# A change to a kernel

A Trainium2 kernel in Tile for eight cores. Each change is traced through the code before it is run; then its result is given, and at the end why.

## The inputs

From the reference program:

~~~python
kernel_name = 'mk_seq_preln_d2_jaxref_r8_9f8cfd'
~~~

The reference program's inputs, by name, type and shape, before any split over the cores:

~~~text
L0_attn_x: bfloat16 [4, 512, 256]
L0_attn_q_kernel: bfloat16 [16, 256, 128]
L0_attn_kv_kernel: bfloat16 [2, 8, 256, 128]
L0_attn_out_kernel: bfloat16 [16, 128, 256]
L0_attn_q_norm_scale: bfloat16 [128]
L0_attn_k_norm_scale: bfloat16 [128]
L0_ffn_gate_w: bfloat16 [16, 256]
L0_ffn_w1: bfloat16 [16, 352, 256]
L0_ffn_w2: bfloat16 [16, 256, 176]
L0_ffn_shared_w1: bfloat16 [704, 256]
L0_ffn_shared_w2: bfloat16 [256, 352]
L1_attn_Wq: bfloat16 [256, 256]
L1_attn_Wk: bfloat16 [256, 256]
L1_attn_Wv: bfloat16 [256, 256]
L1_attn_Wo: bfloat16 [256, 256]
L1_attn_bo: bfloat16 [256]
L1_ffn_w1: bfloat16 [1024, 256]
L1_ffn_b1: bfloat16 [1024]
L1_ffn_w2: bfloat16 [256, 1024]
L1_ffn_b2: bfloat16 [256]
~~~

## The kernel

This version passes the check below. Parts that the changes do not touch are left out, as marked.

~~~python
import math
import ml_dtypes
import numpy as np
from concourse import bass, mybir
from concourse.libnrt import get_dma_mask_from_physical, logical_to_physical_core_id
BF, F16, F32, I32 = mybir.dt.bfloat16, mybir.dt.float16, mybir.dt.float32, mybir.dt.int32
ACT = mybir.ActivationFunctionType
ALU = mybir.AluOpType
AX = mybir.AxisListType
POOL = mybir.EngineType.Pool
ALL = [list(range(8))]
CORES = ("core_a", "core_b", "hbm")
ATTN_SCALE = 0.08838834764831845
SET_EXP, SET_LN_EXP, SET_GELU, SET_SILU = 0, 6, 10, 18
SUM_LO, SUM_HI = 1e-30, 1e30
def input_shard_spec():
    return {
        "L0_attn_x": (("core_a", "core_b"), None, None),
        "L0_attn_q_kernel": ("hbm", None, None),
        "L0_attn_kv_kernel": (None, "hbm", None, None),
        "L0_attn_out_kernel": ("hbm", None, None),
        "L0_ffn_w1": (CORES, None, None),
        "L0_ffn_w2": (CORES, None, None),
        "L1_ffn_w1": (CORES, None),
        "L1_ffn_w2": (None, CORES),
    }
def _const_tables():
    bf = ml_dtypes.bfloat16
    ident = np.eye(128, dtype=np.float32)
    blk = np.kron(np.eye(2), np.full((64, 64), 1.0 / 128.0)).astype(np.float32)
    p = np.arange(128)[:, None]
    c = np.arange(128)[None, :]
    masks = np.concatenate([(p <= c), (p > c)], axis=1).astype(np.float32)
    negm = np.where(masks > 0, 0.0, -1e30).astype(np.float32)
    frac = np.arange(0, 128, 2, dtype=np.float32) / 128
    ts = np.float32(10000.0) ** frac
    ang = (np.arange(512, dtype=np.float32)[None, :] / ts[:, None]).astype(np.float32)
    cos = np.concatenate([np.cos(ang)] * 2, axis=0)
    sin = np.concatenate([np.sin(ang)] * 2, axis=0)
    big = np.concatenate([ident, blk, masks, negm, negm], axis=1).astype(bf)
    big16 = np.concatenate([ident, cos, sin], axis=1).astype(np.float16)
    flat = np.full((8, 3, 128), 16, np.int64)
    for r in range(8):
        f = np.arange(352)
        flat[r].reshape(-1)[:352] = 2 * r + f // 176
    sel = np.zeros((17, 25, 128), np.float32)
    for k, row in enumerate(flat.reshape(24, 128)):
        sel[row, k, np.arange(128)] = 1.0
    sel[16, 24, :] = 1.0
    return big, big16, sel.reshape(17, 25 * 128).astype(bf)
def _peer(arm, rank):
    phys = logical_to_physical_core_id(arm.logical - arm.logical % 8 + rank)
    return dict(
        pid=phys % 8,
        routing_id=arm.pa.rid,
        dma_engine_mask=get_dma_mask_from_physical(arm.pa.phys, phys),
    )
def kernel(tc, ins, outs):
    nc = tc.nc
    ins = {k: v[:] for k, v in ins.items()}
    V, S, G, P, SY = nc.vector, nc.scalar, nc.gpsimd, nc.tensor, nc.sync
    with tc.high_priority():
        pid = nc.sync.partition_id()
        vhalf = nc.vector.partition_id() % 2
    half = pid % 2
    big_np, big16_np, sel_np = _const_tables()
    big_d = nc.inline_tensor(big_np, name="ktab")
    big16_d = nc.inline_tensor(big16_np, name="ktab16")
    sel_d = nc.inline_tensor(sel_np, name="ksel")
    import contextlib
    with contextlib.ExitStack() as st:
        cp = st.enter_context(tc.sbuf_pool(name="consts", bufs=1))
        def T(shape, dt, name):
            return cp.tile(shape, dt, name=name)
        sp = st.enter_context(tc.sbuf_pool(name="small", bufs=4))
        p0cm = tc.sbuf_pool(name="l0", bufs=1)
        l0p = p0cm.__enter__()
        def T0(shape, dt, name):
            return l0p.tile(shape, dt, name=name)
        def act_table(set_id):
            ld = mybir.InstLoadActFuncSet(name=nc.get_next_instruction_name(), act_func_set_id=set_id, ins=[], outs=[])
            return tc.keep_in_program_order(S.add_instruction(ld))
        act_table(SET_LN_EXP)
        xin = T0([128, 4, 256], BF, "xin")
        xd = ins["L0_attn_x"].rearrange("b t d -> (b t) d")
# ... lines 86 to 95 left out
        SY.dma_start(out=big16[:], in_=big16_d[:, :])
        ident16, cosT, sinT = big16[:, 0:128], big16[:, 128:640], big16[:, 640:1152]
        big = T([128, 1024], BF, "big")
        S.dma_start(out=big[:], in_=big_d[:, :])
        ident, blk, masks = big[:, 0:128], big[:, 128:256], big[:, 256:512]
        negm2 = big[:, 512:1024].rearrange("p (a b) -> p a b", a=2)
        wq = T0([128, 8, 2, 128], BF, "wq")
# ... lines 103 to 111 left out
        sw1 = ins["L0_ffn_shared_w1"].rearrange("(g i) h -> i g h", g=2)
        SY.dma_start(out=nat1[96:128, :, 2, :], in_=sw1[bass.ds(pid * 32, 32)])
        nat2 = T0([128, 2, 384], BF, "nat2")
        for e in range(2):
# ... lines 116 to 119 left out
        sw2 = ins["L0_ffn_shared_w2"].rearrange("(k p) i -> p k i", p=128)
        SY.dma_start(out=nat2[:, :, 352:384], in_=sw2[:, :, bass.ds(pid * 32, 32)])
        f1n = T0([128, 256], BF, "f1n")
        SY.dma_start(out=f1n[:], in_=ins["L1_ffn_w1"])
# ... lines 124 to 131 left out
        wo = T0([128, 8, 256], BF, "wo")
        SY.dma_start(out=wo[:], in_=ins["L0_attn_out_kernel"].rearrange("n h d -> h n d"))
        xown = T([128, 2, 256], BF, "xown")
        SY.dma_start(out=xown[:], in_=xd[bass.ds(half * 256, 256)].rearrange("(t p) d -> p t d", p=128))
        l1w = T([128, 4, 2, 256], BF, "l1w")
        for i, nm in enumerate(("L1_attn_Wq", "L1_attn_Wk", "L1_attn_Wv")):
            SY.dma_start(out=l1w[:, i], in_=ins[nm].rearrange("(p k) c -> p k c", k=2))
        SY.dma_start(out=l1w[:, 3], in_=ins["L1_attn_Wo"].rearrange("(k p) c -> p k c", p=128))
        sel = T([128, 25 * 128], BF, "sel")
        brow = T([128, 1024], BF, "brow")
        ones1 = T([128, 256], BF, "ones1")
        G.memset(ones1[:], 1.0)
        econst = T([128, 2, 16], F32, "econst")
        G.memset(econst[:], math.e)
        onesf = T([128, 128], F32, "onesf")
        G.memset(onesf[:], 1.0)
        epst = T([128, 4], F32, "epst")
        G.memset(epst[:, 0:1], 1e-5)
        G.memset(epst[:, 1:2], 1e-6)
        G.memset(epst[:, 2:3], math.log(ATTN_SCALE))
        gqf = T0([128, 2, 3], F32, "gqf")
        tabs = T0([128, 2, 4, 512], F16, "tabs")
        wpad = T([128, 2, 2, 16, 32], BF, "wpad")
        G.memset(wpad[:], 0.0)
        G.memset(brow[:], 0.0)
        G.memset(sel[:], 0.0)
        SY.dma_start(out=sel[0:17, :], in_=sel_d[:, :])
        SY.dma_start(out=brow[0:1, :], in_=ins["L1_ffn_b1"].unsqueeze(0))
        bob2 = T([128, 2, 256], BF, "bob2")
        SY.dma_start(out=bob2[:, 0, :], in_=ins["L1_attn_bo"].unsqueeze(0).to_broadcast([128, 256]))
        SY.dma_start(out=bob2[:, 1, :], in_=ins["L1_ffn_b2"].unsqueeze(0).to_broadcast([128, 256]))
        va = T([128, 4, 4, 129], F16, "va")
        G.memset(va[:, :, :, 128:129], 1.0)
        every = T([128, 8, 2822], BF, "every")
        slot = T0([128, 2822], BF, "slot")
        wc = T([128, 2, 2, 96], BF, "wc")
        w2c = T([128, 256], BF, "w2c")
        gT = T([128, 2, 16], BF, "gT")
        xnT = T0([128, 2, 512], F16, "xnT")
        qT = T0([128, 4, 2, 512], F16, "qT")
# ... lines 172 to 174 left out
        PT = T0([128, 4, 4, 2, 256], BF, "PT")
        enc = T0([128, 4, 8, 128], F16, "enc")
        rca = T([128, 32], F32, "rca")
        prec = T([128, 2, 256], F16, "prec")
        x1 = T([128, 2, 256], F32, "x1")
        x2 = T([128, 2, 256], F32, "x2")
        xlT = T([128, 2, 256], F16, "xlT")
        xpT = T([128, 2, 256], F16, "xpT")
        def layer_norm(src, ntile, dst, psum, tag, dstT, step=1):
            dT = dstT.rearrange("p k (t c) -> p k t c", c=128)
            for t0 in range(0, ntile, step):
                mv = sp.tile([128, step, 2], F32, name="mv", tag=f"mv{step}")
                for t in range(step):
                    bs = sp.tile([128, 6], F32, name="bs")
                    V.bn_stats(bs[:], src[:, t0 + t, :])
                    V.bn_aggr(mv[:, t, :], bs[:])
                rs = sp.tile([128, step], F32, name="rs", tag=f"rs{step}")
                S.activation(rs[:], mv[:, :, 1], ACT.Ln, bias=epst[:, 0:1])
                S.activation(rs[:], rs[:], ACT.Exp, scale=-0.5)
                for t in range(step):
                    V.tensor_scalar(dst[:, t0 + t, :], src[:, t0 + t, :], mv[:, t, 0:1], rs[:, t : t + 1], op0=ALU.subtract, op1=ALU.mult)
                pt = psum.tile([128, 2, step, 128], F16, name="lnT", tag=tag[(t0 // step) % len(tag)])
                for t in range(step):
                    for k in range(2):
                        P.transpose(pt[:, k, t, :], dst[:, t0 + t, k::2], ident16)
                V.tensor_copy(dT[:, :, t0 : t0 + step, :], pt[:])
        def unsafe_flag(rcp, n, psum, tag, bufs=1):
            ok = sp.tile([128, n], F32, name="ok", tag=f"ok{n}")
            V.tensor_scalar(ok[:], rcp, SUM_HI, None, op0=ALU.is_le)
            cnt = sp.tile([128, 1], F32, name="cnt")
            V.scalar_tensor_tensor(ok[:], rcp, SUM_LO, ok[:], op0=ALU.is_ge, op1=ALU.mult)
            V.tensor_reduce(cnt[:], ok[:], axis=AX.X, op=ALU.add)
            ps = psum.tile([1, 1], F32, name="flg", tag=tag, bufs=bufs)
            P.matmul(ps[:], lhsT=cnt[:], rhs=onesf[:, 0:1], start=True, stop=True)
            fl = sp.tile([1, 1], I32, name="fl")
            V.tensor_scalar(fl[:], ps[:], 128.0 * n - 0.5, None, op0=ALU.is_lt)
            return nc.values_load(fl[:], min_val=0, max_val=1)
        with tc.psum_pool(name="ps0", bufs=1, reuse_waits="tile") as ps0, tc.sbuf_pool(name="w0", bufs=2, reuse_waits="tile") as wp:
            def pt(shape, dt, tag, bufs=1):
                return ps0.tile(shape, dt, name=tag, tag=tag, bufs=bufs)
            xn = T0([128, 4, 256], F16, "xn")
            mv = T0([128, 4, 2], F32, "mv0")
            rs = T0([128, 4], F32, "rs0")
            wkr = T0([128, 2, 2, 2, 2, 64], BF, "wkr")
            wqr = T0([128, 4, 2, 2, 2, 64], BF, "wqr")
# ... lines 220 to 222 left out
            def first(key, shape, dt, bufs):
                if key not in tl:
                    tl[key] = wp.tile(shape, dt, name=key[0], bufs=bufs)
                return tl[key]
            def TB(e, i, c):
                col = (0, 1, 0, 2)[c]
                src = sinT if c >= 2 else cosT
                sc_ = gqf[:, i, (0, 1, 0, 2)[c] : (0, 1, 0, 2)[c] + 1]
                if e is S:
                    S.activation(tabs[:, i, c, :], src, ACT.Copy, scale=sc_)
                else:
                    e.tensor_scalar(tabs[:, i, c, :], src, sc_, None, op0=ALU.mult)
            def AR(e, n):
                for s in range(2):
                    if n < 2:
                        V.tensor_copy(wkr[:, n, s], wk[:, 2 * n : 2 * n + 2, :, 64 * s : 64 * s + 64].rearrange("p i k c -> p k i c"))
                    else:
                        n0 = 4 * ((n - 2) // 2) + n % 2
                        V.tensor_copy(wqr[:, n - 2, s], wq[:, n0 : n0 + 3 : 2, :, 64 * s : 64 * s + 64].rearrange("p i k c -> p k i c"))
            def PJ(e, n, s):
                w = wkr[:, n] if n < 2 else wqr[:, n - 2]
                if s == 0:
                    tl["pj", n] = pt([128, 2, 512], F32, "sc", 2)
                for k in range(2):
                    P.matmul(tl["pj", n][:, s, :], lhsT=w[:, s, k].rearrange("p i c -> p (i c)"), rhs=xnT[:, k, :], start=k == 0, stop=k == 1)
            def CP(e, n, s):
                S.copy(first(("qs", n), [128, 2, 512], F16, 4)[:, s, :], tl["pj", n][:, s, :])
            def SQ(e, n, s):
                qs, sq = tl["qs", n][:, s, :], first(("sq", n), [128, 2, 512], BF, 5)[:, s, :]
                if e is S:
                    S.activation(sq, qs, ACT.Square)
                else:
                    e.tensor_tensor(sq, qs, qs, op=ALU.mult)
            def rot(n):
                return (1, kT[:, n]) if n < 2 else (0, qT[:, n - 2])
            def RU(e, n):
                gi, dst = rot(n)
                V.tensor_tensor(dst, tl["qs", n][:], tabs[:, gi, 0:2, :], op=ALU.mult)
            def RW(e, n):
                gi, dst = rot(n)
                for s in range(2):
                    V.tensor_tensor(first(("w", n), [128, 2, 512], F16, 4)[:, 1 - s, :], tl["qs", n][:, s, :], tabs[:, gi, 2 + s, :], op=ALU.mult)
            def RA(e, n):
                gi, dst = rot(n)
                V.tensor_tensor(dst, dst, tl["w", n][:], op=ALU.add)
            def SSK(e, n):
                tl["ssk", n] = pt([128, 8], F32, "a", 4)
                for j in range(4):
                    for s in range(2):
                        P.matmul(tl["ssk", n][:, 2 * j : 2 * j + 2], lhsT=tl["sq", n][:, s, 128 * j : 128 * j + 128], rhs=blk[:, 0::64], start=s == 0, stop=s == 1)
            def RK(e, n):
                r = rk[:, 8 * n : 8 * n + 8]
                S.activation(r, tl["ssk", n][:], ACT.Ln, bias=epst[:, 1:2])
                S.activation(r, r, ACT.Exp, scale=-0.5, bias=epst[:, 2:3])
            def SS(e, n):
                tl["ss", n] = pt([128, 512], F32, "a", 4)
                for s in range(2):
                    P.matmul(tl["ss", n][:], lhsT=blk, rhs=tl["sq", n][:, s, :], start=s == 0, stop=s == 1)
            def LN(e, n):
                S.activation(tl["ss", n][:], tl["ss", n][:], ACT.Ln, bias=epst[:, 1:2])
            def EX(e, n):
                tl["r", n] = wp.tile([128, 512], F16, name="r", bufs=2)
                S.activation(tl["r", n][:], tl["ss", n][:], ACT.Exp, scale=-0.5)
            def QS(e, n):
                dst = qT[:, n - 2]
                V.tensor_tensor(dst, dst, tl["r", n][:].unsqueeze(1).to_broadcast([128, 2, 512]), op=ALU.mult)
            def VP(e, j):
                tl["v", j] = pt([128, 512], F32, "a", 4)
                for k in range(2):
                    P.matmul(tl["v", j][:], lhsT=xnT[:, k, 128 * j : 128 * j + 128], rhs=wv[:, :, k, :], start=k == 0, stop=k == 1)
            def VC(e, j):
                S.copy(va[:, j, :, 0:128], tl["v", j][:].rearrange("p (g h) -> p g h", g=4))
# ... lines 295 to 303 left out
            def WT(e, b):
                tl["wt", b] = pt([128, 8, 128], BF, "a", 4)
                for i, blck in enumerate(blocks[8 * b : 8 * b + 8]):
                    P.transpose(tl["wt", b][:, i, :], blck, ident)
            def WC(e, b):
                n = len(blocks[8 * b : 8 * b + 8])
                S.copy(slot[:, b * 1024 : b * 1024 + n * 128], tl["wt", b][:, 0:n, :].rearrange("p a b -> p (a b)"))
            def LW(e):
                tl["lw"] = tp = pt([128, 8, 128], BF, "a", 4)
                for g in range(2):
                    for k in range(2):
                        P.transpose(tp[:, g * 2 + k, 0:96], natc[0:96, g, k::2], ident[0:96, 0:96])
                for hh in range(2):
                    P.transpose(tp[0:96, 4 + hh, :], natc2[:, hh, :], ident)
                for k in range(2):
                    P.transpose(tp[:, 6 + k, 0:16], gwn[:, k::2], ident[0:16, 0:16])
            def LC(e):
                tp = tl["lw"]
                V.tensor_copy(wc[:].rearrange("p g k c -> p (g k) c"), tp[:, 0:4, 0:96])
                V.tensor_copy(w2c[0:96, :], tp[0:96, 4:6, :].rearrange("p a b -> p (a b)"))
                V.tensor_copy(gT[:], tp[:, 6:8, 0:16])
            def WS(e, c):
                if c == 0:
                    V.tensor_reduce(fa[:, 0:1], f1n[:], axis=AX.X, op=ALU.add, apply_absolute_value=True)
                    V.tensor_reduce(fa[:, 1:2], f2n[:], axis=AX.XY, op=ALU.add, apply_absolute_value=True)
                    return
                for c in range(3):
                    term = slot[:, 2816 + 2 * c : 2818 + 2 * c]
                    e.tensor_copy(term, fa[:])
                    if c < 2:
                        e.tensor_tensor(fa[:], fa[:], term, op=ALU.subtract)
            def BC(e):
                with tc.collective(replica_groups=ALL, shared_outs=[every[:]], sems=1) as cc:
                    (recv,) = cc.sems
                    inc = cc.remote_dma_broadcast_einops(every[:], slot[:], remote_sem=recv, repeat="R p f -> S p R f")
                    cc.wait_inc(recv, inc, acquire=[every[:]])
            def SC(e, kp, j):
                nq = 256 if j < 3 else 128
                tl["sc", kp, j] = sc = pt([128, 2, 2, 256], F32, "sc", 2)
                for h in range(2):
                    for s in range(2):
                        for i in range(2):
                            b = slice(64 * i, 64 * i + 64)
                            P.matmul(sc[:, i, h, 0:nq], lhsT=kT[b, kp, s, 128 * j : 128 * j + 128], rhs=qT[b, 2 * kp + h, s, 128 * j : 128 * j + nq], start=s == 0, stop=s == 1)
            def XP(e, kp, j, i):
                nq = 256 if j < 3 else 128
                S.activation(PT[:, 2 * kp + i, j, :, 0:nq], tl["sc", kp, j][:, i, :, 0:nq], ACT.Exp, scale=rk[:, kp * 8 + j * 2 + i : kp * 8 + j * 2 + i + 1])
            def MK(e, kp, j, i):
                nq = 256 if j < 3 else 128
                pt_ = PT[:, 2 * kp + i, j, :, 0:nq]
                e.tensor_tensor(pt_, pt_, masks[:, 0:nq].unsqueeze(1).to_broadcast([128, 2, nq]), op=ALU.mult)
            def PV(e, kp, t, i):
                g = 2 * kp + i
                js = [j for j in (t - 1, t) if j >= 0]
                tl["o", t, g] = o = pt([128, 2, 129], F32, "a", 4)
                for h in range(2):
                    for j in js:
                        P.matmul(o[:, h, :], lhsT=PT[:, g, j, h, (t - j) * 128 : (t - j) * 128 + 128], rhs=va[:, j, g, :], start=j == js[0], stop=j == js[-1])
            def RC(e, kp, t, i):
                g = 2 * kp + i
                V.reciprocal(rca[:, t * 8 + 2 * g : t * 8 + 2 * g + 2], tl["o", t, g][:, :, 128])
            def EN(e, kp, t, i):
                g = 2 * kp + i
                rc = rca[:, t * 8 + 2 * g : t * 8 + 2 * g + 2]
                V.tensor_tensor(enc[:, t, 2 * g : 2 * g + 2, :], tl["o", t, g][:, :, 0:128], rc.unsqueeze(2).to_broadcast([128, 2, 128]), op=ALU.mult)
            def ET(e, a, t):
                tl["et", a, t] = pt([128, 4, 128], F16, "a", 4)
                for n in range(4):
                    P.transpose(tl["et", a, t][:, n, :], enc[:, t, 4 * a + n, :], ident16)
            def EC(e, a, t):
                (S.copy if e is S else V.tensor_copy)(enc[:, t, 4 * a : 4 * a + 4], tl["et", a, t][:])
            def OP(e, a, t):
                if a == 0:
                    ops = tl["op", t] = pt([128, 256], F32, "a", 4)
                    ops = ops[:]
                else:
                    if t == 0:
                        tl["ops"] = pt([128, 4, 256], F32, "sc", 2)
                    ops = tl["ops"][:, t, :]
                for n in range(4 * a, 4 * a + 4):
                    P.matmul(ops, lhsT=enc[:, t, n, :], rhs=wo[:, n, :], start=n == 4 * a, stop=n == 4 * a + 3)
            def OC(e, t):
                (S.copy if e is S else V.tensor_copy)(partA[:, t, :], tl["op", t][:])
            def X0(e):
                V.tensor_tensor(x1[:], partA[:, bass.ds(vhalf * 2, 2), :], xown[:], op=ALU.add)
            def FL(e, c):
                if c == 0:
                    ok = sp.tile([128, 32], F32, name="ok")
                    V.tensor_scalar(ok[:], rca[:], SUM_HI, None, op0=ALU.is_le)
                    tl["cnt"] = sp.tile([128, 1], F32, name="cnt")
                    V.scalar_tensor_tensor(ok[:], rca[:], SUM_LO, ok[:], op0=ALU.is_ge, op1=ALU.mult)
                    V.tensor_reduce(tl["cnt"][:], ok[:], axis=AX.X, op=ALU.add)
                elif c == 1:
                    tl["fl"] = pt([1, 1], F32, "a", 4)
                    P.matmul(tl["fl"][:], lhsT=tl["cnt"][:], rhs=onesf[:, 0:1], start=True, stop=True)
                else:
                    tl["flag"] = sp.tile([1, 1], I32, name="fl")
                    V.tensor_scalar(tl["flag"][:], tl["fl"][:], 128.0 * 32 - 0.5, None, op0=ALU.is_lt)
            def SD(e):
                V.tensor_tensor(send[:], partA[:, bass.ds((1 - vhalf) * 2, 2), :], tl["ops"][:, bass.ds((1 - vhalf) * 2, 2), :], op=ALU.add)
            fns = dict(TB=TB, AR=AR, PJ=PJ, CP=CP, SQ=SQ, RU=RU, RW=RW, RA=RA, SSK=SSK, RK=RK, SS=SS, LN=LN, EX=EX, QS=QS, VP=VP, VC=VC, WT=WT)
            fns.update(WC=WC, LW=LW, LC=LC, WS=WS, BC=BC, SC=SC, XP=XP, MK=MK, PV=PV, RC=RC, EN=EN, ET=ET, EC=EC, OP=OP, OC=OC, X0=X0, FL=FL, SD=SD)
# ... lines 406 to 431 left out
            with tc.manual_schedule(engines={mybir.EngineType.PE, mybir.EngineType.Activation, mybir.EngineType.DVE}):
                def stats(t):
                    bs = sp.tile([128, 6], F32, name="bs")
                    V.bn_stats(bs[:], xin[:, t, :])
                    return bs
                def rsqrt(t):
                    S.activation(rs[:, t : t + 2], mv[:, t : t + 2, 1], ACT.Ln, bias=epst[:, 0:1])
                    S.activation(rs[:, t : t + 2], rs[:, t : t + 2], ACT.Exp, scale=-0.5)
                def apply(t):
                    V.tensor_scalar(xn[:, t, :], xin[:, t, :], mv[:, t, 0:1], rs[:, t : t + 1], op0=ALU.subtract, op1=ALU.mult)
                def turn(t0):
                    ps = pt([128, 2, 2, 128], F16, "a", 4)
                    for t in range(2):
                        for k in range(2):
                            P.transpose(ps[:, k, t, :], xn[:, t0 + t, k::2], ident16)
                    return ps
                warm = pt([128, 2, 512], F32, "sc", 2)
                def keep_warm(n):
                    for i in range(n):
                        P.matmul(warm[:, 0, 0:256], lhsT=ones1[:, 0:128], rhs=ones1[:], start=True, stop=True)
                keep_warm(14)
                b = [stats(0), stats(1)]
                V.bn_aggr(mv[:, 0, :], b[0][:])
                V.bn_aggr(mv[:, 1, :], b[1][:])
                rsqrt(0)
                b += [stats(2), stats(3)]
                V.bn_aggr(mv[:, 2, :], b[2][:])
                V.bn_aggr(mv[:, 3, :], b[3][:])
                rsqrt(2)
                apply(0)
                apply(1)
                for hb in range(2):
                    V.tensor_copy(gqf[64 * hb : 64 * hb + 64, :, 0:2], gq[:])
                xt = xnT[:].rearrange("p k (t c) -> p k t c", c=128)
                tr0 = turn(0)
                apply(2)
                apply(3)
                V.tensor_scalar(gqf[:, :, 2], gqf[:, :, 1], -1.0, None, op0=ALU.mult)
                keep_warm(2)
                tr2 = turn(2)
                V.tensor_copy(xt[:, :, 0:2, :], tr0[:])
                AR(V, first_pair)
                V.tensor_copy(xt[:, :, 2:4, :], tr2[:])
                keep_warm(2)
                engine = dict(S=S, V=V, G=G, P=P)
                for task in order:
                    name, eng = task.split(":")
                    name, *arg = name.split(",")
                    if name != "AR" or int(arg[0]) != first_pair:
                        fns[name](engine[eng], *map(int, arg))
                flag = nc.values_load(tl["flag"][:], min_val=0, max_val=1)
                V.tensor_tensor(x1[:], x1[:], tl["ops"][:, bass.ds(vhalf * 2, 2), :], op=ALU.add)
            with tc.If(flag != 0):
                identf = T0([128, 128], F32, "identf")
                V.tensor_copy(identf[:], ident)
                kf = kT[:].rearrange("p g s t -> p (g s t)")
                qf = qT[:].rearrange("p n s t -> p (n s t)")
                vf = va[:].rearrange("p j g h -> p j (g h)")
                ef = enc[:].rearrange("p t n h -> p t (n h)")
                with tc.For_i(0, 2, 1) as kp:
                    kk = xn[:].rearrange("p t d -> p (t d)").rearrange("p (s t) -> p s t", s=2)
                    V.tensor_copy(kk.rearrange("p s t -> p (s t)"), kf[:, bass.ds(kp * 1024, 1024)])
                    with tc.For_i(0, 2, 1) as h:
                        qq = xin[:].bitcast(F16).rearrange("p t d -> p (t d)").rearrange("p (s t) -> p s t", s=2)
                        V.tensor_copy(qq.rearrange("p s t -> p (s t)"), qf[:, bass.ds(kp * 2048 + h * 1024, 1024)])
                        for i in range(2):
                            b = slice(64 * i, 64 * i + 64)
                            for t in range(4):
                                js = [j for j in (t - 1, t) if j >= 0]
                                n_ = len(js)
                                sm = wp.tile([128, 2, 128], F32, name="sm", bufs=1)
                                for c, j in enumerate(js):
                                    m0 = (t - j) * 128
                                    sc = pt([128, 128], F32, "a", 4)
                                    for s in range(2):
                                        P.matmul(sc[:], lhsT=kk[b, s, 128 * j : 128 * j + 128], rhs=qq[b, s, 128 * t : 128 * t + 128], start=s == 0, stop=s == 1)
                                    ssb = wp.tile([128, 128], F32, name="ssb", bufs=1)
                                    V.scalar_tensor_tensor(ssb[:], sc[:], rk[:, bass.ds(kp * 8 + (j * 2 + i), 1)], masks[:, m0 : m0 + 128], op0=ALU.mult, op1=ALU.mult)
                                    V.tensor_tensor(ssb[:], ssb[:], negm2[:, 0, m0 : m0 + 128], op=ALU.add)
                                    st_ = pt([128, 128], F32, "a", 4)
                                    P.transpose(st_[:], ssb[:], identf[:])
                                    V.tensor_copy(sm[:, c, :], st_[:])
                                mx = sp.tile([128, 1], F32, name="mx")
                                V.tensor_reduce(mx[:], sm[:, 0:n_, :], axis=AX.XY, op=ALU.max, negate=True)
                                pb = wp.tile([128, 2, 128], BF, name="pb", bufs=1)
                                S.activation(pb[:, 0:n_, :], sm[:, 0:n_, :], ACT.Exp, bias=mx[:])
                                o = pt([128, 129], F32, "sc", 2)
                                for c, j in enumerate(js):
                                    st_ = pt([128, 128], BF, "a", 4)
                                    P.transpose(st_[:], pb[:, c, :], ident)
                                    pj = wp.tile([128, 128], BF, name="pj", bufs=1)
                                    V.tensor_copy(pj[:], st_[:])
                                    P.matmul(o[:], lhsT=pj[:], rhs=vf[:, j, bass.ds(kp * 258 + 129 * i, 129)], start=c == 0, stop=c == n_ - 1)
                                rr = sp.tile([128, 1], F32, name="rr")
                                V.reciprocal(rr[:], o[:, 128:129])
                                V.tensor_scalar(ef[:, t, bass.ds(kp * 512 + h * 128 + 256 * i, 128)], o[:, 0:128], rr[:], None, op0=ALU.mult)
                part = wq[:, 0:4].bitcast(F16).rearrange("p n k h -> p n (k h)")
                encs = wk[:].bitcast(F16).rearrange("p n k h -> p (n k) h")
                eff = enc[:].rearrange("p t n h -> p (t n h)")
                pf = part.rearrange("p t d -> p (t d)")
                with tc.For_i(0, 4, 1) as t:
                    et = pt([128, 8, 128], F16, "a", 4)
                    for n in range(8):
                        P.transpose(et[:, n, :], eff[:, bass.ds(t * 1024 + 128 * n, 128)], ident16)
                    V.tensor_copy(encs, et[:])
                    ops = pt([128, 256], F32, "a", 4)
                    for n in range(8):
                        P.matmul(ops[:], lhsT=encs[:, n, :], rhs=wo[:, n, :], start=n == 0, stop=n == 7)
                    V.tensor_copy(pf[:, bass.ds(t * 256, 256)], ops[:])
                po = part.rearrange("p t d -> p (t d)")
                V.tensor_copy(send[:].rearrange("p t d -> p (t d)"), po[:, bass.ds((1 - vhalf) * 512, 512)])
                V.tensor_tensor(x1[:], part[:, bass.ds(vhalf * 2, 2), :], xown[:], op=ALU.add)
        for i in range(2):
            G.tensor_copy(wpad[:, i, :, :, 0:16], l1w[:, i].rearrange("p k (n c) -> p k n c", c=16))
        def pair_exchange(dst, src_of, stream):
            with tc.collective(replica_groups=ALL, shared_outs=[dst[:]], sems=1, stream=stream) as cc:
                (recv,) = cc.sems
                for arm in tc.SwitchCoreId(n=128, engines=[POOL]):
                    rank = arm.logical % 8
                    to = _peer(arm, rank ^ 1)
                    cc.remote_dma(dst[:], src_of(rank), remote_sem=recv, **to)
                    cc.wait_inc(recv, bin(to["dma_engine_mask"]).count("1"), acquire=[dst[:]])
        pair_exchange(prec, lambda rank: send[:], "x0")
        p0cm.__exit__(None, None, None)
        with tc.psum_pool(name="ps1", bufs=1, reuse_waits="tile") as ps1, tc.sbuf_pool(name="w1", bufs=3, reuse_waits="tile") as wp:
            def pt(shape, dt, tag, bufs=1):
                return ps1.tile(shape, dt, name=tag, tag=tag, bufs=bufs)
            xm = T([128, 2, 256], F16, "xm")
            xmT = T([128, 2, 256], F16, "xmT")
            for t in range(2):
                V.tensor_tensor(x1[:, t, :], x1[:, t, :], prec[:, t, :], op=ALU.add)
            layer_norm(x1, 2, xm, ps1, ("misc", "y0"), xmT[:])
            act_table(SET_SILU)
            lg = pt([128, 2, 16], F32, "misc")
            for t in range(2):
                for k in range(2):
                    P.matmul(lg[:, t, :], lhsT=xmT[:, k, 128 * t : 128 * t + 128], rhs=gT[:, k, :], start=k == 0, stop=k == 1)
            comb = T([128, 2, 17], BF, "comb")
            G.memset(comb[:, :, 16:17], 1.0)
            combT = T([128, 256], BF, "combT")
            G.memset(combT[:], 0.0)
            lgs = T([128, 2, 16], F32, "lgs")
            V.tensor_copy(lgs[:], lg[:])
            m8 = T([128, 2, 8], F32, "m8")
            ex = T([128, 2, 16], F32, "ex")
            sm = T([128, 2], F32, "esum")
            for t in range(2):
                V.max(m8[:, t, :], lgs[:, t, :])
            V.tensor_tensor(ex[:], lgs[:], m8[:, :, 0:1].to_broadcast([128, 2, 16]), op=ALU.subtract)
            G.tensor_tensor(ex[:], econst[:], ex[:], op=ALU.pow)
            V.tensor_reduce(sm[:], ex[:], axis=AX.X, op=ALU.add)
            V.reciprocal(sm[:], sm[:])
            for t in range(2):
                V.scalar_tensor_tensor(ex[:, t, :], lgs[:, t, :], m8[:, t, 5:6], ex[:, t, :], op0=ALU.is_ge, op1=ALU.mult)
                V.tensor_scalar(comb[:, t, 0:16], ex[:, t, :], sm[:, t : t + 1], None, op0=ALU.mult)
                ct = pt([17, 128], BF, "misc")
                P.transpose(ct[:], comb[:, t, :], ident)
                V.tensor_copy(combT[0:17, 128 * t : 128 * t + 128], ct[:])
            y = [pt([128, 256], F32, f"y{t}") for t in range(2)]
            for i in range(25):
                r, j = divmod(i, 3)
                n = 128 if i < 24 else 96
                gu = pt([128, 2, 256], F32, "gu", 3)
                for g in range(2):
                    for k in range(2):
                        if i < 24:
                            c0 = ((j * 2 + g) * 2 + k) * 128
                            w = every[:, r, c0 : c0 + 128]
                        else:
                            w = wc[:, g, k, :]
                        P.matmul(gu[0:n, g, :], lhsT=w, rhs=xmT[:, k, :], start=k == 0, stop=k == 1)
                cb = pt([128, 256], F32, "cb", 2)
                P.matmul(cb[0:n], lhsT=sel[:, 128 * i : 128 * i + n], rhs=combT[:], start=True, stop=True)
                sg = wp.tile([128, 256], BF, name="sg")
                S.activation(sg[0:n], gu[0:n, 0, :], ACT.Silu)
                hh = wp.tile([128, 256], BF, name="hh")
                V.tensor_tensor(hh[0:n], gu[0:n, 1, :], sg[0:n], op=ALU.mult)
                ac = wp.tile([128, 256], BF, name="ac")
                V.tensor_tensor(ac[0:n], cb[0:n], hh[0:n], op=ALU.mult)
                w2 = every[:, r, 1536 + 256 * j : 1792 + 256 * j] if i < 24 else w2c[0:96, :]
                for t in range(2):
                    P.matmul(y[t][:], lhsT=ac[0:n, 128 * t : 128 * t + 128], rhs=w2, start=i == 0, stop=i == 24)
            act_table(SET_LN_EXP)
            for t in range(2):
                V.tensor_tensor(x2[:, t, :], x1[:, t, :], y[t][:], op=ALU.add)
        p2 = st.enter_context(tc.sbuf_pool(name="l1", bufs=1, reuse_waits="tile"))
        def T2(shape, dt, name):
            return p2.tile(shape, dt, name=name)
        x3 = T2([128, 2, 256], F32, "x3")
        x2b = T2([128, 2, 256], F32, "x2b")
        x3b = T2([128, 2, 256], F32, "x3b")
        v1a = T2([128, 4, 16, 17], F16, "v1a")
        G.memset(v1a[:, :, :, 16:17], 1.0)
        fq = T2([128, 2, 8, 256], BF, "fq")
        gath = T2([128, 8, 2, 256], BF, "gath")
        G.memset(gath[:], 0.0)
        fneg = T2([128, 2, 8, 256], BF, "fneg")
        thr = T([128, 2, 2], F32, "thr")
        with tc.psum_pool(name="ps2", bufs=1, reuse_waits="tile") as ps2, tc.sbuf_pool(name="w2", bufs=3, reuse_waits="tile") as wp:
            def pt(shape, dt, tag, bufs=1):
                return ps2.tile(shape, dt, name=tag, tag=tag, bufs=bufs)
            xl = T([128, 2, 256], F16, "xl")
            with tc.high_priority():
                layer_norm(x2, 2, xl, ps2, ("o0", "o1"), xlT[:])
            pair_exchange(xpT, lambda rank: xlT[:], "x1")
            q1T = T2([128, 4, 256], F16, "q1T")
            k1T = T2([128, 4, 512], F16, "k1T")
            npj = [0]
            def pj_bank():
                npj[0] += 1
                return pt([128, 2, 256], F32, f"o{npj[0] % 2}")
            def project(i, h, src, dst, copy):
                ps = pj_bank()
                for a in range(2):
                    for k in range(2):
                        P.matmul(ps[:, a, :], lhsT=wpad[:, i, k, 8 * h + 4 * a : 8 * h + 4 * a + 4, :], rhs=src[:, k, :], start=k == 0, stop=k == 1)
                return copy(dst[:, 2 * h : 2 * h + 2, :], ps[:])
            def values(s, src):
                ps = pj_bank()
                for t in range(2):
                    for k in range(2):
                        P.matmul(ps[:, t, :], lhsT=src[:, k, 128 * t : 128 * t + 128], rhs=l1w[:, 2, k, :], start=k == 0, stop=k == 1)
                V.tensor_copy(v1a[:, 2 * s : 2 * s + 2, :, 0:16], ps[:].rearrange("p t (n c) -> p t n c", c=16))
# ... lines 655 to 659 left out
            def probs(hp, c):
                hg, i0 = divmod(2 * hp, 4)
                sc = pt([128, 2, 2, 256], F32, "sc", 3)
                for jj in range(2):
                    for a in range(2):
                        b0 = 32 * (i0 + a)
                        jt = 2 * c + jj
                        P.matmul(sc[:, a, jj, :], lhsT=k1T[b0 : b0 + 32, hg, 128 * jt : 128 * jt + 128], rhs=q1T[b0 : b0 + 32, hg, :], start=True, stop=True)
                pe = wp.tile([128, 2, 2, 256], BF, name="pe", bufs=8)
                S.activation(pe[:], sc[:], ACT.Exp, scale=0.25)
                pts[hp, c] = pe
            def weighted(hp):
                for a in range(2):
                    n = 2 * hp + a
                    for t in range(2):
                        for jt in range(4):
                            P.matmul(ob[t][:, n, :], lhsT=pts[hp, jt // 2][:, a, jt % 2, 128 * t : 128 * t + 128], rhs=v1a[:, jt, n, :], start=jt == 0, stop=jt == 3)
            AHEAD = 4
# ... lines 678 to 686 left out
            project(1, 1, xpT, k1T[:, :, 256:512], V.tensor_copy)
            ob = [None, None]
            for t in range(2):
                ob[t] = pt([128, 16, 17], F32, f"o{t}")
            for hp in range(8):
# ... lines 692 to 695 left out
                if hp == 0:
                    fsum = sp.tile([128, 2], F32, name="fsum")
                    V.tensor_reduce(fsum[:], every[:, :, 2816:2822].rearrange("p r (c i) -> p i r c", i=2), axis=AX.XY, op=ALU.add)
                    fs = pt([128, 4, 256], F32, "sc", 3)
                    P.matmul(fs[:, 0, 0:2], lhsT=onesf[:], rhs=fsum[:], start=True, stop=True)
                    V.tensor_scalar(thr[:, :, 0], fs[:, 0, 0:2], 1.0 / 262144.0, 1e-8, op0=ALU.mult, op1=ALU.max)
                    V.tensor_scalar(thr[:, :, 1], thr[:, :, 0], -0.5, None, op0=ALU.mult)
                    V.tensor_scalar(thr[:, :, 0], thr[:, :, 0], 0.5, None, op0=ALU.mult)
                    for i in range(2):
                        src = every[:, :, 2304 + 256 * i : 2560 + 256 * i]
                        V.tensor_scalar(fneg[:, i], src, thr[:, i, 1:2], None, op0=ALU.is_lt)
                        V.tensor_scalar(fq[:, i], src, thr[:, i, 0:1], None, op0=ALU.is_gt)
                        V.tensor_tensor(fq[:, i], fq[:, i], fneg[:, i], op=ALU.subtract)
                    for t in range(2):
                        V.tensor_tensor(x2b[:, t, :], x2[:, t, :], bob2[:, 0, :], op=ALU.add)
            o1T = T2([128, 2, 2, 128], F16, "o1T")
            xf = T2([128, 2, 256], F16, "xf")
# ... lines 713 to 715 left out
            def normalise():
                for t in range(2):
                    V.reciprocal(rc1[:, t, :], ob[t][:, :, 16])
                    V.tensor_tensor(o1[:, t], ob[t][:, :, 0:16], rc1[:, t, :].unsqueeze(2).to_broadcast([128, 16, 16]), op=ALU.mult)
            def finish(t):
                tp = pt([128, 2, 128], F16, f"o{t}")
                for k in range(2):
                    P.transpose(tp[:, k, :], o1[:, t].rearrange("p n c -> p (n c)")[:, 128 * k : 128 * k + 128], ident16)
                V.tensor_copy(o1T[:, :, t, :], tp[:])
                ps = pt([128, 256], F32, f"o{t}")
                for k in range(2):
                    P.matmul(ps[:], lhsT=o1T[:, k, t, :], rhs=l1w[:, 3, k, :], start=k == 0, stop=k == 1)
                V.tensor_tensor(x3[:, t, :], x2b[:, t, :], ps[:], op=ALU.add)
                layer_norm(x3[:, t : t + 1, :], 1, xf[:, t : t + 1, :], ps2, (f"o{t}",), xfT[:, :, 128 * t : 128 * t + 128])
                G.tensor_tensor(x3b[:, t, :], x3[:, t, :], bob2[:, 1, :], op=ALU.add)
# ... lines 731 to 743 left out
            def tail():
                for t in range(2):
                    finish(t)
                for t in range(2):
                    ffn(t)
# ... lines 749 to 751 left out
            with tc.If(flag1 != 0):
# ... lines 753 to 756 left out
                with tc.For_i(0, 4, 1) as hg:
                    qk = wp.tile([128, 768], F16, name="qk", bufs=1)
                    V.tensor_copy(qk[:, 0:256], qf[:, bass.ds(hg * 256, 256)])
                    V.tensor_copy(qk[:, 256:768], kf[:, bass.ds(hg * 512, 512)])
                    for i in range(4):
                        for t in range(2):
# ... lines 763 to 765 left out
                            mx = sp.tile([128, 1], F32, name="mx")
                            V.tensor_reduce(mx[:], sf, axis=AX.X, op=ALU.max)
                            V.tensor_scalar(mx[:], mx[:], -0.25, None, op0=ALU.mult)
                            pb = wp.tile([128, 512], BF, name="pb1", bufs=1)
# ... lines 770 to 773 left out
                            pj = wp.tile([128, 4, 128], BF, name="pj1", bufs=1)
# ... lines 775 to 778 left out
                            rr = sp.tile([128, 1], F32, name="rr")
# ... lines 780 to 797 left out
        S.dma_start(out=od[:, 0], in_=outb[:])
        SY.dma_start(out=od[:, 1:8], in_=gath[:, 1:8])
~~~

## The check

Each version is built for the chip and then run in the instruction-level simulator with its race detector on. The run must end, and the outputs must be finite and agree with the reference within bounds. A version can fail by a data race, a semaphore race, a deadlock, NaN or inf, wrong values, a read of memory that it has not written, or a refusal by the build. The simulator fills memory that was never written with NaN and refuses most reads of bytes that still belong to an earlier tile. Tile gives a tile its slot at its first write; tiles of one tag take their slots in the order in which the code first writes them, while other ready work may be reordered; a deadlock over slots is found when the kernel is built.

## Change 1, to the kernel above

~~~diff
--- before.py
+++ after.py
@@ -59,9 +59,7 @@
     nc = tc.nc
     ins = {k: v[:] for k, v in ins.items()}
     V, S, G, P, SY = nc.vector, nc.scalar, nc.gpsimd, nc.tensor, nc.sync
-    with tc.high_priority():
-        pid = nc.sync.partition_id()
-        vhalf = nc.vector.partition_id() % 2
+    pid = nc.sync.partition_id()
     half = pid % 2
     big_np, big16_np, sel_np = _const_tables()
     big_d = nc.inline_tensor(big_np, name="ktab")
@@ -141,8 +139,6 @@
         brow = T([128, 1024], BF, "brow")
         ones1 = T([128, 256], BF, "ones1")
         G.memset(ones1[:], 1.0)
-        econst = T([128, 2, 16], F32, "econst")
-        G.memset(econst[:], math.e)
         onesf = T([128, 128], F32, "onesf")
         G.memset(onesf[:], 1.0)
         epst = T([128, 4], F32, "epst")
@@ -445,6 +441,7 @@
                         for k in range(2):
                             P.transpose(ps[:, k, t, :], xn[:, t0 + t, k::2], ident16)
                     return ps
+                vhalf = V.partition_id() % 2
                 warm = pt([128, 2, 512], F32, "sc", 2)
                 def keep_warm(n):
                     for i in range(n):
@@ -480,7 +477,7 @@
                     if name != "AR" or int(arg[0]) != first_pair:
                         fns[name](engine[eng], *map(int, arg))
                 flag = nc.values_load(tl["flag"][:], min_val=0, max_val=1)
-                V.tensor_tensor(x1[:], x1[:], tl["ops"][:, bass.ds(vhalf * 2, 2), :], op=ALU.add)
+                ops4 = tl["ops"]
             with tc.If(flag != 0):
                 identf = T0([128, 128], F32, "identf")
                 V.tensor_copy(identf[:], ident)
@@ -541,6 +538,8 @@
                 po = part.rearrange("p t d -> p (t d)")
                 V.tensor_copy(send[:].rearrange("p t d -> p (t d)"), po[:, bass.ds((1 - vhalf) * 512, 512)])
                 V.tensor_tensor(x1[:], part[:, bass.ds(vhalf * 2, 2), :], xown[:], op=ALU.add)
+                V.memset(ops4[:], 0.0)
+            V.tensor_tensor(x1[:], x1[:], ops4[:, bass.ds(vhalf * 2, 2), :], op=ALU.add)
         for i in range(2):
             G.tensor_copy(wpad[:, i, :, :, 0:16], l1w[:, i].rearrange("p k (n c) -> p k n c", c=16))
         def pair_exchange(dst, src_of, stream):
@@ -558,39 +557,21 @@
                 return ps1.tile(shape, dt, name=tag, tag=tag, bufs=bufs)
             xm = T([128, 2, 256], F16, "xm")
             xmT = T([128, 2, 256], F16, "xmT")
-            for t in range(2):
-                V.tensor_tensor(x1[:, t, :], x1[:, t, :], prec[:, t, :], op=ALU.add)
-            layer_norm(x1, 2, xm, ps1, ("misc", "y0"), xmT[:])
-            act_table(SET_SILU)
-            lg = pt([128, 2, 16], F32, "misc")
-            for t in range(2):
-                for k in range(2):
-                    P.matmul(lg[:, t, :], lhsT=xmT[:, k, 128 * t : 128 * t + 128], rhs=gT[:, k, :], start=k == 0, stop=k == 1)
             comb = T([128, 2, 17], BF, "comb")
             G.memset(comb[:, :, 16:17], 1.0)
             combT = T([128, 256], BF, "combT")
             G.memset(combT[:], 0.0)
             lgs = T([128, 2, 16], F32, "lgs")
-            V.tensor_copy(lgs[:], lg[:])
             m8 = T([128, 2, 8], F32, "m8")
             ex = T([128, 2, 16], F32, "ex")
+            th = T([128, 2, 16], F32, "th")
             sm = T([128, 2], F32, "esum")
-            for t in range(2):
-                V.max(m8[:, t, :], lgs[:, t, :])
-            V.tensor_tensor(ex[:], lgs[:], m8[:, :, 0:1].to_broadcast([128, 2, 16]), op=ALU.subtract)
-            G.tensor_tensor(ex[:], econst[:], ex[:], op=ALU.pow)
-            V.tensor_reduce(sm[:], ex[:], axis=AX.X, op=ALU.add)
-            V.reciprocal(sm[:], sm[:])
-            for t in range(2):
-                V.scalar_tensor_tensor(ex[:, t, :], lgs[:, t, :], m8[:, t, 5:6], ex[:, t, :], op0=ALU.is_ge, op1=ALU.mult)
-                V.tensor_scalar(comb[:, t, 0:16], ex[:, t, :], sm[:, t : t + 1], None, op0=ALU.mult)
-                ct = pt([17, 128], BF, "misc")
-                P.transpose(ct[:], comb[:, t, :], ident)
-                V.tensor_copy(combT[0:17, 128 * t : 128 * t + 128], ct[:])
-            y = [pt([128, 256], F32, f"y{t}") for t in range(2)]
-            for i in range(25):
+            held = {}
+            def block(i):
+                return 128 if i < 24 else 96
+            def gate_up(i):
                 r, j = divmod(i, 3)
-                n = 128 if i < 24 else 96
+                n = block(i)
                 gu = pt([128, 2, 256], F32, "gu", 3)
                 for g in range(2):
                     for k in range(2):
@@ -600,20 +581,97 @@
                         else:
                             w = wc[:, g, k, :]
                         P.matmul(gu[0:n, g, :], lhsT=w, rhs=xmT[:, k, :], start=k == 0, stop=k == 1)
+                sg = wp.tile([128, 256], BF, name="sg")
+                S.activation(sg[0:n], gu[0:n, 0, :], ACT.Silu)
+                return gu, sg
+            def hidden(i, gu, sg):
+                n = block(i)
+                held[i] = wp.tile([128, 256], BF, name="hh", bufs=7)
+                V.tensor_tensor(held[i][0:n], gu[0:n, 1, :], sg[0:n], op=ALU.mult)
+            def down(i):
+                r, j = divmod(i, 3)
+                n = block(i)
                 cb = pt([128, 256], F32, "cb", 2)
                 P.matmul(cb[0:n], lhsT=sel[:, 128 * i : 128 * i + n], rhs=combT[:], start=True, stop=True)
-                sg = wp.tile([128, 256], BF, name="sg")
-                S.activation(sg[0:n], gu[0:n, 0, :], ACT.Silu)
-                hh = wp.tile([128, 256], BF, name="hh")
-                V.tensor_tensor(hh[0:n], gu[0:n, 1, :], sg[0:n], op=ALU.mult)
                 ac = wp.tile([128, 256], BF, name="ac")
-                V.tensor_tensor(ac[0:n], cb[0:n], hh[0:n], op=ALU.mult)
+                V.tensor_tensor(ac[0:n], cb[0:n], held[i][0:n], op=ALU.mult)
+                return ac
+            def add_out(i, ac):
+                r, j = divmod(i, 3)
+                n = block(i)
                 w2 = every[:, r, 1536 + 256 * j : 1792 + 256 * j] if i < 24 else w2c[0:96, :]
                 for t in range(2):
                     P.matmul(y[t][:], lhsT=ac[0:n, 128 * t : 128 * t + 128], rhs=w2, start=i == 0, stop=i == 24)
-            act_table(SET_LN_EXP)
-            for t in range(2):
-                V.tensor_tensor(x2[:, t, :], x1[:, t, :], y[t][:], op=ALU.add)
+            with tc.manual_schedule(engines={mybir.EngineType.PE, mybir.EngineType.Activation, mybir.EngineType.DVE}):
+                mv = T([128, 2, 2], F32, "mvm")
+                rs = T([128, 2], F32, "rsm")
+                V.tensor_tensor(x1[:, 0, :], x1[:, 0, :], prec[:, 0, :], op=ALU.add)
+                G.tensor_tensor(x1[:, 1, :], x1[:, 1, :], prec[:, 1, :], op=ALU.add)
+                for t in range(2):
+                    bs = sp.tile([128, 6], F32, name="bs")
+                    V.bn_stats(bs[:], x1[:, t, :])
+                    V.bn_aggr(mv[:, t, :], bs[:])
+                    S.activation(rs[:, t : t + 1], mv[:, t, 1:2], ACT.Ln, bias=epst[:, 0:1])
+                    S.activation(rs[:, t : t + 1], rs[:, t : t + 1], ACT.Exp, scale=-0.5)
+                act_table(SET_SILU)
+                for t in range(2):
+                    V.tensor_scalar(xm[:, t, :], x1[:, t, :], mv[:, t, 0:1], rs[:, t : t + 1], op0=ALU.subtract, op1=ALU.mult)
+                y = []
+                for t in range(2):
+                    xt = pt([128, 2, 128], F16, f"y{t}")
+                    for k in range(2):
+                        P.transpose(xt[:, k, :], xm[:, t, k::2], ident16)
+                    V.tensor_copy(xmT[:, :, 128 * t : 128 * t + 128], xt[:])
+                lg = pt([128, 2, 16], F32, "misc")
+                for t in range(2):
+                    for k in range(2):
+                        P.matmul(lg[:, t, :], lhsT=xmT[:, k, 128 * t : 128 * t + 128], rhs=gT[:, k, :], start=k == 0, stop=k == 1)
+                V.tensor_copy(lgs[:], lg[:])
+                for t in range(2):
+                    V.max(m8[:, t, :], lgs[:, t, :])
+                V.tensor_tensor(th[:], lgs[:], m8[:, :, 0:1].to_broadcast([128, 2, 16]), op=ALU.subtract)
+                S.activation(th[:], th[:], ACT.Tanh, scale=0.5)
+                first = [gate_up(0), gate_up(1)]
+                V.tensor_scalar(ex[:], th[:], -1.0, 1.0, op0=ALU.mult, op1=ALU.add)
+                V.reciprocal(ex[:], ex[:])
+                V.scalar_tensor_tensor(ex[:], th[:], 1.0, ex[:], op0=ALU.add, op1=ALU.mult)
+                hidden(0, *first[0])
+                V.tensor_reduce(sm[:], ex[:], axis=AX.X, op=ALU.add)
+                for t in range(2):
+                    V.scalar_tensor_tensor(ex[:, t, :], lgs[:, t, :], m8[:, t, 5:6], ex[:, t, :], op0=ALU.is_ge, op1=ALU.mult)
+                V.reciprocal(sm[:], sm[:])
+                hidden(1, *first[1])
+                for t in range(2):
+                    V.tensor_scalar(comb[:, t, 0:16], ex[:, t, :], sm[:, t : t + 1], None, op0=ALU.mult)
+                hidden(2, *gate_up(2))
+                ct = pt([17, 2, 128], BF, "misc")
+                for t in range(2):
+                    P.transpose(ct[:, t, :], comb[:, t, :], ident)
+                V.tensor_copy(combT[0:17, :], ct[:].rearrange("p t c -> p (t c)"))
+                hidden(3, *gate_up(3))
+                y = [pt([128, 256], F32, f"y{t}") for t in range(2)]
+                done = 0
+                queue = []
+                for i in range(4, 25):
+                    gu = gate_up(i)
+                    n = 1 if i < 8 or i - done < 3 else 2
+                    queue.append((done, down(done)))
+                    done += 1
+                    hidden(i, *gu)
+                    if n == 2:
+                        queue.append((done, down(done)))
+                        done += 1
+                    while len(queue) > 1:
+                        add_out(*queue.pop(0))
+                while done < 25:
+                    queue.append((done, down(done)))
+                    done += 1
+                    add_out(*queue.pop(0))
+                while queue:
+                    add_out(*queue.pop(0))
+                act_table(SET_LN_EXP)
+                for t in range(2):
+                    V.tensor_tensor(x2[:, t, :], x1[:, t, :], y[t][:], op=ALU.add)
         p2 = st.enter_context(tc.sbuf_pool(name="l1", bufs=1, reuse_waits="tile"))
         def T2(shape, dt, name):
             return p2.tile(shape, dt, name=name)
~~~

### Trace

1. The diff, in order.
 - Top: `pid` loses its priority block, and `vhalf` moves into the first manual schedule as `V.partition_id() % 2`.
 - `econst` and its memset go.
 - End of layer 0: the DVE add of `tl["ops"]` (PSUM tag "sc", two banks) into `x1` moves after the `If`. A memset of `ops4` is added inside the `If`.
 - Expert layer: layer norm is written out, with the `x1` half-adds on DVE and GpSimd. The Pool `pow` becomes a Tanh formula.
 - The 25 blocks are split into `gate_up`, `hidden`, `down` and `add_out`, with `hh` at 7 buffers. PE, ACT and DVE are put in program order. Tags "y0", "y1", "misc", "gu" and "cb" are touched.

2. Is `vhalf` bound before use? `X0` and `SD` are closures over the kernel's scope. They run in `for task in order`, after `vhalf = V.partition_id() % 2`. The fallback and the add after it come later still. The printed uses are all DVE instructions, and the value is made on DVE. Lines 86 to 131 are partly left out and are not judged.

3. Arithmetic of the moved add.
 - Flag 0: `X0` leaves partA half plus `xown`, and the add after the `If` brings in the `ops4` half. That is the old sum.
 - Flag 1: `x1` becomes `part` plus `xown`, then `V.memset(ops4[:], 0.0)` makes the later add zero.
 - The memset is fp32 on PSUM from VectorE, which the Trainium skill's PSUM page permits (4-byte dtype). The later add has one PSUM input, within that page's limit.
 - The sums agree on both paths.

4. Does the longer life of `ops4` block "sc"? The tag has two slots of 4 KiB, and "a" has four banks, so 8 banks in all. `ops4` holds one slot past the `If`. Inside the `If`, `o = pt([128, 129], F32, "sc", 2)` is made 8 times per loop body (2 values of i, 4 of t).
 - Each `o` is read by `V.reciprocal` and `V.tensor_scalar` before the next `o` is written, so one slot can serve all eight.
 - Slots come from a free pool. The other slot held a score tile, whose readers (`XP`) precede the probabilities that `enc` and `ops` need, so it comes free.
 - A strictly alternating ring would send the second `o` to `ops4`'s slot, which is freed only after the `If`, and would deadlock. Free-pool allocation does not alternate. This place closes on that, with some risk left.

5. Is `ops4` complete before the add? `OP` with a == 1 writes `tl["ops"][:, t, :]` for t = 0 to 3, and the old add read the same halves. The add sits inside the `ps0` scope, so `ps1` does not take those banks until the tile's release.

6. The written-out layer norm. `x1[:, 0]` is added on DVE and `x1[:, 1]` on GpSimd, all in SBUF, so GpSimd touches no PSUM. `bn_stats` of `x1[:, 1]` reads what Pool wrote, a dependency that Tile tracks. The names `mvm` and `rsm` are new. Each column of `mv` and `rs` is written before it is read. `rs` is exp(-0.5 ln(var + 1e-5)), as before. The transposes fill `xt[:, k, :]` and the copy fills `xmT[:, :, 128t..]`, both halves before `lg`.

7. Rebinding names: `first`, `mv`, `rs` and `xt` shadow names that layer 0 used. The printed layer-0 closures were called while the earlier manual schedule was traced, so nothing printed calls the list `first`. `layer_norm` has its own `mv` and `rs`.

8. Formula. With z ≤ 0 and th = tanh(z/2), `ex` is 1 − th, then its reciprocal, then (th + 1) times it, which is exp(z). The denominator lies in [1, 2], so no division by zero. At z = −20 the numerator loses relative precision, but the term is about 1e-9 against a sum of at least 1. The sum is taken before the top-6 mask, as before.

9. Is Tanh in the loaded set? ACT order is Ln, Exp, Ln, Exp, load of set 18, Tanh, Silu. The skill's ScalarE page names tanh in the exp and sigmoid sets. For set 18 the Trainium skill does not say. It warns that a missing function gives wrong values without a fault, and that the back end normally places a load before an activation that needs one. The question stays open as a risk, not a fault.

10. PSUM in `ps1`: misc 1, y0 1, y1 1, gu 3, cb 2, so 8 banks. `ct` as `[17, 2, 128]` bf16 is 512 bytes, with two transposes of 128 elements each from a 4-byte boundary. `ct` takes misc after `lg`, whose only reader is the copy to `lgs`, earlier on DVE. The `y` accumulators take y0 and y1 after the `xt` copies, also earlier on DVE.

11. Run of the pipeline.
 - Before the loop: gate_up 0 to 3 and hidden 0 to 3. gate_up(3) takes gu slot 0 after hidden(0), which precedes the `ct` copy on DVE.
 - i = 4 to 7: one `down` each (0 to 3). At i = 4 the queue holds one and nothing is added. i = 5 adds 0, i = 6 adds 1, i = 7 adds 2, leaving [3].
 - i = 8: 8 − 4 = 4, so n = 2: down 4, hidden 8, down 5. The queue reaches [3, 4, 5], three `ac` tiles in three slots. ac5 needs ac2 free, and add_out(2) was issued at i = 7.
 - i = 9: 9 − 6 = 3, n = 2: downs 6 and 7, done = 8. ac6 and ac7 wait on add_out 3 and 4, issued at i = 8.
 - i = 10: difference 2, so n = 1 from here. At i = 24 down(22) leaves done = 23 and queue [22].
 - Tail: down 23, add 22, down 24, add 23, add 24. All 25 are added in order, with `start` at 0 and `stop` at 24.

12. Waits across engines.
 - At i = 8 PE order is gu8, cb4, cb5, add3, add4, and DVE order is ac4, hidden8, ac5. cb5 waits for ac3, earlier on DVE. hidden8 waits for gu8, earlier on PE. ac5 waits for cb5, which does not wait for ac5.
 - hidden(7) takes hidden(0)'s slot, read by ac0 at i = 4. hidden(11) needs ac4, long past. sg(i) needs hidden(i − 3).
 - No cycle appears at these trips or in the tail.

13. Broadcast data: `gate_up(0)` now reads `every` before the router is finished. Its arrival is tied by `acquire=[every[:]]` on Pool, ahead of pair exchange x0, whose result `x1` needs anyway. No new Pool wait depends on these blocks.

14. Partial rows: block 24 uses 96 rows in gu, sg, hh, cb, ac and `w2c[0:96]`, so nothing unwritten is read. `combT` is zeroed in full before rows 0 to 16 are copied.

15. Space: `hh` grows by 4 × 512 bytes in a pool opened after l0 is closed; `th` replaces `econst` at the same size.

16. The removed `econst` has no printed reader besides the removed `pow`; the omitted lines (partly left out: ffn) are not judged.

17. No printed line yields a fault on every schedule. The riskiest new access is the read of `ops4` after an `If` that cycles "sc"; the free slot beside it and the in-`If` memset close it. Tanh's table set is the second risk. The forecast is that the version passes.

Verdict before the run: it passes the check (chance of passing: 77 in 100).

### Result

The version deadlocked.

~~~text
concourse.bass_interp.DeadlockException: Deadlock detected!
Tile sc_863 (needed by I-823, BassTileLoopBlock from kernel.py::488) is waiting for a slot of tag 'sc' (without tag= or offset=, a tile's tag is its name) of pool 'ps0' (bufs=2); only 1 of that tag's slots is held (by sc_662), but this control-flow block can't start until as many are free as its body uses.
If the tiles on a line above must be live at the same time, raise bufs= for their tag or give some of them another tag.
Core 0, ins I-1117, BassTileLoopBlock from kernel.py::529 deadlocked waiting for instruction I-982, InstTensorScalarPtr from kernel.py::524 to complete in instruction I-1117
Core 0, ins I-1117, BassTileLoopBlock from kernel.py::529 deadlocked waiting for instruction I-1042, InstTensorScalarPtr from kernel.py::524 to complete in instruction I-1117
Core 0, ins I-1117, BassTileLoopBlock from kernel.py::529 deadlocked waiting for instruction I-1110, InstMatmult from kernel.py::518 to start in instruction I-1117
Core 0, ins I-1117, BassTileLoopBlock fr
~~~

## Trying a fix

The message says that the loop at line 488, `with tc.For_i(0, 2, 1) as kp:`, cannot start: one of the two "sc" slots is held by sc_662, and its body, whose first tile is sc_863, uses two. The body writes eight tiles `o = pt([128, 129], F32, "sc", 2)`. The holder is `tl["ops"]`: the change moved its last read behind the `If` as `ops4`. Step 4 counted one free slot as enough, but the block must have its whole need free before it starts. The lines about I-1117, the loop at 529, follow from this; the last one is cut. The fallback must therefore need no "sc" slot while `ops4` lives. Tag "a" has four one-bank slots, and `o` takes 516 bytes; new banks are not available. No other printed tile in the `If` uses "sc".

~~~diff
--- before.py
+++ after.py
@@ -513,5 +513,5 @@
                                 pb = wp.tile([128, 2, 128], BF, name="pb", bufs=1)
                                 S.activation(pb[:, 0:n_, :], sm[:, 0:n_, :], ACT.Exp, bias=mx[:])
-                                o = pt([128, 129], F32, "sc", 2)
+                                o = pt([128, 129], F32, "a", 4)
                                 for c, j in enumerate(js):
                                     st_ = pt([128, 128], BF, "a", 4)
~~~

With `o` in "a", no printed tile of the `If` asks for "sc", so `ops4` may keep its slot. The total stays at 8 banks. Beside a live `o` only short-lived score and transpose tiles need slots; `o` needs no tile written after its own key block's transposes, so four slots suffice. The last "a" tile before the `If`, the flag sum, is read before the flag loads. Tanh's table set and the new expert schedule remain untested risks. Chance of passing: 80 in 100.

The patched version passed the check.

The run confirms the cure for the check; it was not run on a chip. `o` now shares four "a" slots with the fallback's score and transpose tiles; the moved add stays. Corrections: "whose first tile is sc_863": the message only says the loop needs it; the body writes "a" tiles and `sm` before its first "sc" tile. "must therefore need no "sc" slot": a need of one would fit. That the flag sum is the last "a" tile guesses at left-out lines.

## Why change 1 failed

The message states the rule: a control-flow block "can't start until as many are free as its body uses". The slot that `ops4` holds can be released only after the add, and the add comes after the loop: the loop waits for the slot, and the slot waits for code behind the loop. Before the change the last read of `tl["ops"]` stood ahead of the `If`, so both "sc" slots could come free.

On a chip. The build stops while the instructions are being ordered, so no program exists and nothing reaches a chip.

The trace in hindsight. Step 4 went wrong, although it named the right line. It assumed that the loop body could run on the one free slot because each `o` is read before the next is written: "so one slot can serve all eight" and "Free-pool allocation does not alternate". It treated the body as straight-line code, where slots are taken one by one. A `For_i` block is placed as a unit and must find free, at its start, every slot that the tiles first written in its body use. The step even wrote down a deadlock, under an alternating ring, and dismissed it on an unchecked allocator property.

Step 17 repeated the false closure. Step 9's Tanh doubt is no fault under this check: the patched version keeps that line and passed. Step 13 misplaces the wait for `every`: `cc.wait_inc` by default only declares the count and holds no engine, so it does not itself hold Pool ahead of exchange x0; the matmuls that read `every` wait for the count themselves. The failure does not turn on it.

To carry over. When a change lengthens a pool tile's life across a Tile `If` or loop, count the slots of its tag that the block's body uses (here two, for the eight tiles `o`) and add the tiles held across the block that its body does not use; the sum must not exceed `bufs`, even if the body's tiles are used one after another.
